# A change to a kernel

A Trainium2 kernel in raw Bass. Each change is traced through the code before it is run; then its result is given, and at the end why.

## The inputs

From the reference program:

~~~python
kernel_name = 'mk_recurrent_d1_jaxref_r8_5aaa19'
_drawn_inputs = setup_inputs
def setup_inputs(seed: int=0):
    np.random.seed(seed)
    _w = jnp.asarray
    def _L0_attn_setup():
        import jax, jax.numpy as jnp
        import numpy as np
        KEY_DIM = 128
        SCALE = KEY_DIM ** (-0.5)
        key = jax.random.key(seed)
        k1, k2, k3, k4 = jax.random.split(key, 4)
        B, S, E = (4, 256, 128)
        x = jax.random.normal(k1, (B, S, E), dtype=jnp.float32)
        WQ = jax.random.normal(k2, (KEY_DIM, E), dtype=jnp.float32) * E ** (-0.5)
        WK = jax.random.normal(k3, (KEY_DIM, E), dtype=jnp.float32) * E ** (-0.5)
        WV = jax.random.normal(k4, (KEY_DIM, E), dtype=jnp.float32) * E ** (-0.5)
        return {'x': x, 'WQ': WQ, 'WK': WK, 'WV': WV}
    _L0_attn_in = _L0_attn_setup()
    def _L0_ffn_setup():
        import jax, jax.numpy as jnp
        import numpy as np
        EPS = 1e-06
        N_EXPERTS = 8
        def _rms_norm(x, scale, eps=EPS):
            mean_sq = jnp.mean(x.astype(jnp.float32) ** 2, axis=-1, keepdims=True)
            s = scale.astype(jnp.float32) * jax.lax.rsqrt(mean_sq + eps)
            return x * s.astype(x.dtype)
        def _dist2(x, y):
            nx = jnp.sum(x ** 2, axis=-1)[..., :, None]
            ny = jnp.sum(y ** 2, axis=-1)[..., None, :]
            return nx + ny - 2.0 * (x @ y.T)
        key = jax.random.key(seed)
        ks = jax.random.split(key, 5)
        dim, hidden, E = (128, 256, N_EXPERTS)
        x = jax.random.normal(ks[0], (4, 256, dim), dtype=jnp.float32)
        scale = jnp.ones((dim,), dtype=jnp.float32)
        centroids = jax.random.normal(ks[1], (E, dim), dtype=jnp.float32)
        up_w = jax.random.normal(ks[2], (E, dim, hidden * 2), dtype=jnp.float32) * dim ** (-0.5)
        down_w = jax.random.normal(ks[3], (E, hidden, dim), dtype=jnp.float32) * hidden ** (-0.5)
        return {'x': x, 'scale': scale, 'centroids': centroids, 'up_w': up_w, 'down_w': down_w}
    _L0_ffn_in = _L0_ffn_setup()
    _d = {'L0_attn_x': _L0_attn_in['x'], 'L0_attn_WQ': _L0_attn_in['WQ'], 'L0_attn_WK': _L0_attn_in['WK'], 'L0_attn_WV': _L0_attn_in['WV'], 'L0_ffn_scale': _L0_ffn_in['scale'], 'L0_ffn_centroids': _L0_ffn_in['centroids'], 'L0_ffn_up_w': _L0_ffn_in['up_w'], 'L0_ffn_down_w': _L0_ffn_in['down_w']}
    _x0 = _d['L0_attn_x']
    _d['L0_attn_x'] = jax.random.normal(jax.random.fold_in(jax.random.key(seed), 1), (4, 512, 128), dtype=_x0.dtype)
    del _x0
    return _d
def setup_inputs(seed=0):
    import zlib
    import numpy as np
    out = dict(_drawn_inputs(seed))
    spreads = {'L0_ffn_scale': (1.0, 0.2)}
    factors = {}
    for name, (base, spread) in spreads.items():
        noise = np.random.default_rng([zlib.crc32(name.encode()), seed]).standard_normal(out[name].shape)
        drawn = base * np.exp(spread * noise) if base else spread * noise
        out[name] = jnp.asarray(drawn.astype(out[name].dtype))
    for name, factor in factors.items():
        out[name] = (out[name] * factor).astype(out[name].dtype)
    return out
~~~

## The kernel

This version passes the check below. Parts that the changes do not touch are left out, as marked.

~~~python
import concourse.bass as bass
from concourse import mybir
from contextlib import ExitStack
F32 = mybir.dt.float32
BF16 = mybir.dt.bfloat16
I32 = mybir.dt.int32
ALU = mybir.AluOpType
ACT = mybir.ActivationFunctionType
AX = mybir.AxisListType
P = 128
MASKED = -1e30
MAX_FLOOR = -1e29
LN_EPS = 1e-5
RMS_EPS = 1e-6
def build(nc, x_in, wq_in, wk_in, wv_in, scale_in, cent_in, up_in, down_in, out, xf_dram, gate_dram):
    B, S, D = x_in.shape
    E = cent_in.shape[0]
    H = down_in.shape[1]
    H2 = 2 * H
    T = B * S
    NT = T // P
    TB = S // P
    HC = H // P
    PAIRS = NT + E - 1
    PAIR_COLS = -(-PAIRS // 4) * 4
    LAG = E - 1
    SCALE = float(D) ** -0.5
    ROW = D + 1
# ... lines 29 to 34 left out
    with ExitStack() as ctx:
        def sb(name, shape, dt=F32):
            return ctx.enter_context(nc.sbuf_tensor(name, shape, dt))
        def sem(name):
            return ctx.enter_context(nc.semaphore(name))
        bank = [ctx.enter_context(nc.psum_tensor(f"bank{n}", [P, 512], F32)) for n in range(8)]
# ... lines 41 to 82 left out
        mixT = sb("mixT", [P, 4, P])
        attn = sb("attn", [P, NT, D])
        centT_scaled = sb("centT_scaled", [P, E])
        centT_sq = sb("centT_sq", [P, E])
# ... lines 87 to 124 left out
        gate = sb("gate", [P, NT, D])
        gate_tok = sb("gate_tok", [P, NT, D])
        x_loaded = [sem(f"x_loaded{b}") for b in range(B)]
        qk_loaded, v_loaded, small_loaded = sem("qk_loaded"), sem("v_loaded"), sem("small_loaded")
# ... lines 129 to 131 left out
        zeroed, ident_made, consts_made = sem("zeroed"), sem("ident_made"), sem("consts_made")
        stat_step, rad_ready, root_ready, stats_ready = (
            sem(n) for n in ("stat_step", "rad_ready", "root_ready", "stats_ready"))
        xn_ready, xf_ready = sem("xn_ready"), sem("xf_ready")
        xf_stored = [sem(f"xf_stored{b}") for b in range(B)]
        weights_psum, weights_ready = sem("weights_psum"), sem("weights_ready")
        norms_psum = sem("norms_psum")
        xnT_psum, xnT_ready = sem("xnT_psum"), sem("xnT_ready")
        xs_ready, xs_norm_ready, xs_norm_ready_2 = sem("xs_ready"), sem("xs_norm_ready"), sem("xs_norm_ready_2")
        zT_psum, zT_ready = sem("zT_psum"), [sem(f"zT_ready{b}") for b in range(B)]
        dist_psum = sem("dist_psum")
        score_psum, pen_ready, masked_ready, max_ready, prob_ready = (
            sem(n) for n in ("score_psum", "pen_ready", "masked_ready", "max_ready", "prob_ready"))
        probT_psum, probT_ready = sem("probT_psum"), sem("probT_ready")
        mixT_psum, mixT_ready = sem("mixT_psum"), sem("mixT_ready")
        attn_psum, attn_ready, row_inv_ready = sem("attn_psum"), sem("attn_ready"), sem("row_inv_ready")
        route_step, onehot_ready, rank_psum = sem("route_step"), sem("onehot_ready"), sem("rank_psum")
        hot_ready, order_psum, order_ready, pairs_ready = (
            sem(n) for n in ("hot_ready", "order_psum", "order_ready", "pairs_ready"))
        gathered = [sem(f"gathered{t}") for t in range(NT)]
        scattered = sem("scattered")
        mixed_begun = sem("mixed_begun")
        rowsT_psum, rowsT_ready, up_cur_ready, up_psum, silu_ready, hidT_ready = (
            sem(n) for n in ("rowsT_psum", "rowsT_ready", "up_cur_ready", "up_psum", "silu_ready", "hidT_ready"))
        down_psum, mixed_ready, gate_ready = sem("down_psum"), sem("mixed_ready"), sem("gate_ready")
        gates_loaded = [sem(f"gates_loaded{b}") for b in range(B)]
        result_ready = [sem(f"result_ready{b}") for b in range(B + 1)]
        prod_ready, stored = sem("prod_ready"), sem("stored")
        xnT_bank = bank[0:4]
        zT_bank = [bank[4], bank[5], bank[6], bank[5]]
        route_bank = bank[7]
        dist_ps = route_bank[:, 0:NT * 16].rearrange("p (i c) -> p i c", c=16)
        norm_ps = bank[6][:, 256:256 + E]
        rank_ps = route_bank[:, 0:E * NT]
        count_ps = route_bank[:, E * NT:2 * E * NT]
        order_ps = route_bank[:, 256:256 + 2 * NT]
        score_bank = bank[0:3]
        probT_bank = bank[3:5]
        mixT_bank, attn_bank = [bank[5], bank[7]], bank[6]
        last_attn_bank = bank[1]
        up_bank = bank[0:2]
        rowsT_bank = [bank[7], bank[2]]
        down_bank = bank[3:5]
        EARLY = 2 * TB
        def mix_bank(n):
            return mixT_bank[n % 2 if n >= EARLY else 0]
        def width(q):
            return (q + 1) * P
        GATE_LAG = LAG + 3
        STEPS = range(-4, NT + GATE_LAG)
        DRAIN = {-3: EARLY + 1, 0: EARLY + 2, 1: EARLY + 3, 3: EARLY + 4}
        assert EARLY % 3 == 2
        RESUME = {PAIRS - 1: EARLY, PAIRS: EARLY + 1}
        CHUNK = 4
        assert PAIRS <= PAIR_COLS and PAIR_COLS % CHUNK == 0 and CHUNK == TB
        def exists(p):
            return 0 <= p < PAIRS
        def load_numbers(eng, table, name, c, per_pair, most):
            regs = [eng.alloc_register(f"{name}{c * CHUNK + i // per_pair}_{i % per_pair}")
                    for i in range(CHUNK * per_pair)]
            eng.load(regs, table[0:1, c * CHUNK * per_pair:(c + 1) * CHUNK * per_pair])
            return [eng.snap(r, donate=True, min_val=0, max_val=most[i % per_pair]) for i, r in enumerate(regs)]
        def tile_at(t, tile):
            return t[:, bass.ds(tile, 1), :].rearrange("p a d -> p (a d)")
        block = ctx.enter_context(nc.Block())
        @block.sync
        def _(sp):
            for b in range(B):
                sp.dma_start(x[:, b * TB:(b + 1) * TB, :], x_tiles[:, b * TB:(b + 1) * TB, :]
                             ).then_inc(x_loaded[b], 16)
            sp.dma_start(wq[:, :], wq_in).then_inc(qk_loaded, 16)
            sp.dma_start(wk[:, :], wk_in).then_inc(qk_loaded, 16)
            sp.dma_start(cent[:, :], cent_in).then_inc(small_loaded, 16)
            sp.dma_start(scale[:, :], scale_in.rearrange("(p a) -> p a", a=1)).then_inc(small_loaded, 16)
            sp.dma_start(wv[:, :], wv_in).then_inc(v_loaded, 16)
            sp.dma_start(scale_row[:, :], scale_in.rearrange("(a d) -> a d", a=1).broadcast_to([P, D])
                         ).then_inc(scale_row_loaded, 16)
            sp.dma_start(up[:, :].rearrange("p (e n) -> p e n", e=E), up_in.rearrange("e d h -> d e h")
                         ).then_inc(up_loaded, 16)
            sp.dma_start(down[:, :].rearrange("p (e c n) -> p e c n", e=E, c=HC),
                         down_in.rearrange("e (c p) d -> p e c d", p=P)).then_inc(down_loaded, 16)
            for b in range(B):
                sp.wait_ge(xf_ready, (b + 1) * (TB + 1))
                sp.dma_start(xf_tiles[:, b * TB:(b + 1) * TB, :], xf[:, b * TB:(b + 1) * TB, :]
                             ).then_inc(xf_stored[b], 16)
            sp.wait_ge(scattered, 16 * NT)
            for b in range(B):
                sp.dma_start(gate_tok[:, b * TB:(b + 1) * TB, :], gate_tiles[:, b * TB:(b + 1) * TB, :]
                             ).then_inc(gates_loaded[b], 16)
            for b, (first, end) in enumerate([(b * TB, (b + 1) * TB) for b in range(B - 1)] + [(NT - TB, NT - 1), (NT - 1, NT)]):
                sp.wait_ge(result_ready[b], 1)
                sp.dma_start(out_tiles[:, first:end, :], gate_tok[:, first:end, :]).then_inc(stored, 16)
            sp.wait_ge(stored, 16 * (B + 1))
        @block.gpsimd
        def _(pool):
            g = nc.gpsimd
# ... lines 228 to 231 left out
            g.memset(ones[:, :], 1.0).then_inc(zeroed, 1)
            pool.wait_ge(zeroed, 5)
            g.affine_select(out=ident[:, :], in_=ident[:, :], compare_op=ALU.not_equal, fill=1.0, base=0,
                            pattern=[[-1, P]], channel_multiplier=1).then_inc(ident_made, 1)
# ... lines 236 to 245 left out
            def count(dst, pattern, base, lanes):
                g.iota(dst, pattern=pattern, base=base, channel_multiplier=lanes,
                       allow_small_or_imprecise_dtypes=True).then_inc(consts_made, 1)
            count(expert_no[:, :, :], [[1, E], [0, NT]], -E, 0)
            count(lane_no[:, :, :], [[1, P], [0, NT]], 0, 0)
            count(tile_no[:, :, :], [[1, NT], [0, NT]], 0, 0)
            count(token_no[:, 0, :], [[P, NT]], 0, 0)
            count(token_no[:, 1, :], [[0, NT]], 0, 1)
            count(pair_no[:, :, :], [[1, PAIR_COLS], [0, E]], 0, 0)
            count(pair_expert[:, :, :], [[0, PAIR_COLS], [1, E]], 0, 0)
            count(lane_col[:, :], [[0, 1]], 0, 1)
            pool.wait_ge(scale_row_loaded, 16)
            for b in range(B):
                tiles = slice(b * TB, (b + 1) * TB)
                pool.wait_ge(xn_ready, (b + 1) * TB)
                g.tensor_tensor(xs[:, tiles, :], xn[:, tiles, :],
                                scale_row[:, :].unsqueeze(1).broadcast_to([P, TB, D]), ALU.mult
                                ).then_inc(xs_ready, 1)
            pool.wait_ge(stats_ready, 1)
            for b in range(B):
                for i in range(b * TB, (b + 1) * TB):
                    g.tensor_scalar(xf[:, i, 0:D], xn[:, i, :], rroot[:, 1, i:i + 1], 1.0, ALU.mult, ALU.mult
                                    ).then_inc(xf_ready, 1)
                g.tensor_copy(xf[:, b * TB:(b + 1) * TB, D:ROW],
                              root[:, 1, b * TB:(b + 1) * TB].unsqueeze(2)).then_inc(xf_ready, 1)
            for b in range(B):
                pool.wait_ge(xf_stored[b], 16)
            pool.wait_ge(order_ready, 1)
            AHEAD = 3
            for t in range(NT + AHEAD):
                if t < NT:
                    g.indirect_dma_start(rows[:, t, :], None, xf_dram,
                                         bass.IndirectOffsetOnAxis(token_of[:, t:t + 1], 0)
                                         ).then_inc(gathered[t], 16)
                if t >= AHEAD:
                    u = t - AHEAD
                    pool.wait_ge(gathered[u], 16)
                    g.tensor_scalar(mixed[:, u, :], rows[:, u, 0:D], rows[:, u, D:ROW], 1.0, ALU.mult, ALU.mult
                                    ).then_inc(mixed_begun, 1)
            for t in range(NT):
                pool.wait_ge(gate_ready, t + 1)
                g.indirect_dma_start(gate_dram, bass.IndirectOffsetOnAxis(token_of[:, t:t + 1], 0),
                                     gate[:, t, :], None).then_inc(scattered, 16)
            pool.wait_ge(attn_ready, 1)
            pool.wait_ge(gates_loaded[0], 16)
            g.tensor_tensor(gate_tok[:, 0:TB, :], attn[:, 0:TB, :], gate_tok[:, 0:TB, :], ALU.mult).then_inc(prod_ready, 1)
            pool.wait_ge(prod_ready, 1)
            g.tensor_tensor(gate_tok[:, 0:TB, :], gate_tok[:, 0:TB, :], x[:, 0:TB, :], ALU.add).then_inc(result_ready[0], 1)
        @block.scalar
        def _(act):
            a = nc.scalar
            def load_table(func):
                a.activation(table_test[:, :], ones[:, 0:1], func).then_inc(tables_loaded, 1)
            def copy_z(b):
                act.wait_ge(zT_psum, b + 1)
                a.activation(zT[:, b * S:(b + 1) * S], zT_bank[b][:, :], ACT.Copy).then_inc(zT_ready[b], 1)
            def copy_probT(n):
                b, q = divmod(n, TB)
                act.wait_ge(probT_psum, n + 1)
                if b >= 2:
                    act.wait_ge(mixT_psum, n - 2 * TB + 1)
                a.activation(probT[:, b % 2, 0:q + 1, q * P:(q + 1) * P],
                                     probT_bank[n % 2][:, 0:width(q)].rearrange("p (j c) -> p j c", c=P),
                                     ACT.Copy).then_inc(probT_ready, 1)
            def copy_mix(n):
                act.wait_ge(mixT_psum, n + 1)
                if n >= 4:
                    act.wait_ge(attn_psum, n - 3)
                a.activation(mixT[:, n % 4, :], mix_bank(n)[:, 0:P], ACT.Copy).then_inc(mixT_ready, 1)
            act.wait_ge(zeroed, 5)
            load_table(ACT.Sqrt)
            def square_roots(k, row, tiles):
                act.wait_ge(rad_ready, k)
                a.activation(root[:, row, tiles], rad[:, row, tiles], ACT.Sqrt).then_inc(root_ready, 1)
            square_roots(1, 0, slice(0, NT // 2))
            act.wait_ge(weights_psum, 3)
            act.wait_ge(small_loaded, 32)
            a.activation(centT_scaled[:, :], bank[6][:, 0:E], ACT.Identity, bias=0.0,
                         scale=scale[:, 0:1]).then_inc(weights_ready, 1)
            a.activation(centT_sq[:, :], bank[6][:, 0:E], ACT.Square).then_inc(weights_ready, 1)
            a.activation(qk[:, :], bank[4][:, 0:D], ACT.Copy).then_inc(weights_ready, 1)
            a.activation(wvT[:, :], bank[5][:, 0:D], ACT.Copy).then_inc(weights_ready, 1)
            def copy_xT(b):
                act.wait_ge(xnT_psum, b + 1)
                a.activation(xnT[:, b * S:(b + 1) * S], xnT_bank[b][:, :], ACT.Copy).then_inc(xnT_ready, 1)
            def norms(b):
                act.wait_ge(xs_ready, b + 1)
                for i in range(b * TB, (b + 1) * TB):
                    if i >= 2:
                        act.wait_ge(xs_norm_ready, i - 1)
                    a.activation(xs_sq[:, i % 2, :], xs[:, i, :], ACT.Square, accum_out=xs_norm[:, i:i + 1]
                                 ).then_inc(xs_norm_ready, 1)
            copy_xT(0)
            square_roots(2, 0, slice(NT // 2, NT))
            copy_xT(1)
            square_roots(3, 1, slice(0, NT))
            norms(0)
            copy_xT(2)
# ... lines 344 to 348 left out
            def exponentiate(n):
                w = width(n % TB)
                act.wait_ge(max_ready, n + 1)
                a.activation(prob[:, n % 4, 0:w], prob[:, n % 4, 0:w], ACT.Exp, bias=neg_max[:, n:n + 1],
                             scale=SCALE, accum_out=row_sum[:, n:n + 1]).then_inc(prob_ready, 1)
            def attend(n, first, end):
                if first <= n - 5 < end:
                    copy_mix(n - 5)
                if first <= n - 3 < end:
                    copy_probT(n - 3)
                if first <= n - 1 < end:
                    exponentiate(n - 1)
            for n in range(EARLY + 1):
                if n == 1:
                    copy_z(1)
                if n == 4:
                    copy_z(2)
                    copy_z(3)
                attend(n, 0, EARLY)
            act.wait_ge(tables_loaded, 2)
            def step(n):
                if n in DRAIN:
                    attend(DRAIN[n], 0, EARLY)
                if n % TB == 0 and 0 <= n + TB < NT:
                    c = (n + TB) // TB
                    act.wait_ge(rowsT_psum, c + 1)
                    a.activation(rowsT[:, c * TB:(c + 1) * TB, :], rowsT_bank[c % 2][:, :].rearrange("p (i c) -> p i c", c=P),
                                 ACT.Identity, bias=0.0, scale=scale[:, 0:1]).then_inc(rowsT_ready, 1)
                t = n
                if exists(t):
                    act.wait_ge(up_psum, t + 1)
                    if t >= 2:
                        act.wait_ge(hidT_ready, t - 1)
                    a.activation(silu_g[:, t % 2, :, :], up_bank[t % 2][:, H:H2].rearrange("p (c i) -> p c i", c=HC),
                                 ACT.Silu).then_inc(silu_ready, 1)
                t = n - GATE_LAG
                if 0 <= t < NT:
                    act.wait_ge(mixed_ready, t + LAG + 1)
                    a.activation(gate[:, t, :], mixed[:, t, :], ACT.Silu).then_inc(gate_ready, 1)
# ... lines 388 to 392 left out
            load_table(ACT.Exp)
            for n in range(EARLY, NT + 5):
                attend(n, EARLY, NT)
        @block.vector
        def _(dve):
            v = nc.vector
            steps = [0]
            def link(ins, meanwhile=None):
                steps[0] += 1
                done = steps[0]
                ins.then_inc(stat_step, 1)
                if meanwhile:
                    meanwhile()
                dve.wait_ge(stat_step, done)
            def moments(i):
                if i % TB == 0:
                    dve.wait_ge(x_loaded[i // TB], 16)
                return v.bn_stats(bn[:, i, :], x[:, i, :])
            s_ = {n: t[:, :] for n, t in st.items()}
            def deviations(half, meanwhile):
                tiles = slice(half * NT // 2, (half + 1) * NT // 2)
                h = {n: t[:, tiles] for n, t in st.items()}
                mean_e, m2_e, mean_o, m2_o = (bn[:, tiles, c] for c in (1, 2, 4, 5))
                v.tensor_tensor(h["sum"], mean_e, mean_o, ALU.add)
                v.tensor_tensor(h["m2"], m2_e, m2_o, ALU.add)
                link(v.tensor_tensor(h["dif"], mean_e, mean_o, ALU.subtract), lambda: meanwhile[0]())
                link(v.tensor_tensor(h["dsq"], h["dif"], h["dif"], ALU.mult), lambda: meanwhile[1]())
                link(v.scalar_tensor_tensor(out=h["ssq"], in0=h["dsq"], scalar=D / 4, in1=h["m2"],
                                            op0=ALU.mult, op1=ALU.add), lambda: meanwhile[2]())
                v.tensor_scalar(rad[:, 0, tiles], h["ssq"], 1.0 / D, LN_EPS, ALU.mult, ALU.add).then_inc(rad_ready, 1)
                v.tensor_scalar(h["mean"], h["sum"], 0.5, None, ALU.mult)
            def invert_root(half):
                tiles = slice(half * NT // 2, (half + 1) * NT // 2)
                dve.wait_ge(root_ready, half + 1)
                return v.reciprocal(rroot[:, 0, tiles], root[:, 0, tiles])
            def normalise(i):
                v.tensor_scalar(xn[:, i, :], x[:, i, :], st["mean"][:, i:i + 1], rroot[:, 0, i:i + 1],
                                ALU.subtract, ALU.mult).then_inc(xn_ready, 1)
# ... lines 431 to 445 left out
            link(v.tensor_tensor(s_["ratio"], s_["var"], s_["inv"], ALU.mult), lambda: normalise(8))
            v.tensor_scalar(rad[:, 1, :], s_["ratio"], RMS_EPS, None, ALU.add).then_inc(rad_ready, 1)
            for i in range(9, NT):
                normalise(i)
# ... lines 450 to 452 left out
            def over_tiles(ap):
                return ap.unsqueeze(2).broadcast_to([P, E, NT])
            def over_experts(ap):
                return ap.unsqueeze(1).broadcast_to([P, E, NT])
            def norms(b):
                dve.wait_ge(xs_ready, b + 1)
                for i in range(b * TB, (b + 1) * TB):
                    if i >= 2 * TB + 2:
                        dve.wait_ge(xs_norm_ready_2, i - 2 * TB - 1)
                    v.tensor_tensor_reduce(xs_sq[:, 2 + i % 2, :], xs[:, i, :], xs[:, i, :], 1.0, 0.0, ALU.mult, ALU.add,
                                           xs_norm[:, i:i + 1]).then_inc(xs_norm_ready_2, 1)
            def choose_experts():
# ... lines 465 to 469 left out
                dve.wait_ge(norms_psum, 1)
                link(v.tensor_tensor(rt["norms"][:, :, :], over_experts(nx[:, :]), over_tiles(norm_ps), ALU.add))
                dve.wait_ge(dist_psum, 1)
                link(v.scalar_tensor_tensor(out=rt["dot"][:, :, :],
                                            in0=dist_ps[:, :, 0:E].rearrange("p i e -> p e i"), scalar=-2.0,
                                            in1=over_experts(rroot[:, 1, :]), op0=ALU.mult, op1=ALU.mult))
                link(v.tensor_tensor(rt["dist"][:, :, :], rt["norms"][:, :, :], rt["dot"][:, :, :], ALU.add))
                link(v.tensor_reduce(dmin[:, :], rt["dist"][:, :, :].rearrange("p e i -> p i e"), AX.X, ALU.min),
                     lambda: mask_zeros(0))
# ... lines 479 to 485 left out
            def hot_lanes():
                v.tensor_tensor(hot_lane[:, :, :], place_parts_bf[:, 0, :].unsqueeze(1).broadcast_to([P, P, NT]),
                                lane_no[:, :, :], ALU.is_equal).then_inc(hot_ready, 1)
            def place_tokens():
                flat = "p e i -> p (e i)"
                dve.wait_ge(rank_psum, 1)
                link(v.tensor_tensor_scan(rt["cum"][:, :, :].rearrange(flat), carry_on[:, :, :].rearrange(flat),
                                          count_ps, 0.0, ALU.mult, ALU.add), lambda: negate_max(1))
                link(v.tensor_tensor_scan(run[:, 1:E + 1], ones[:, 0:E], rt["cum"][:, :, NT - 1], 0.0,
                                          ALU.mult, ALU.add))
                link(v.tensor_tensor(rt["base"][:, :, :], over_tiles(run[:, 0:E]), rt["cum"][:, :, :], ALU.add),
                     lambda: mask_zeros(2))
                link(v.tensor_tensor(rt["full"][:, :, :].rearrange(flat), rt["base"][:, :, :].rearrange(flat),
                                     rank_ps, ALU.add))
                link(v.tensor_tensor(rt["pick"][:, :, :], rt["full"][:, :, :], onehot[:, :, :], ALU.mult),
                     lambda: find_max(2))
                with nc.allow_low_precision(reason="places are whole numbers below 2^24"):
                    link(v.tensor_reduce(place[:, :], rt["pick"][:, :, :].rearrange("p e i -> p i e"), AX.X, ALU.add))
                v.tensor_scalar(place_parts[:, 1, :], place[:, :], 7, None, ALU.logical_shift_right)
                link(v.tensor_scalar(place_parts[:, 0, :], place[:, :], P - 1, None, ALU.bitwise_and),
# ... lines 506 to 512 left out
            def read_order():
                dve.wait_ge(order_psum, 1)
                with nc.allow_low_precision(reason="tokens are whole numbers below 2^24"):
                    v.tensor_reduce(token_of[:, :], order_ps.rearrange("p (c a) -> p a c", c=2), AX.X, ALU.add
                                    ).then_inc(order_ready, 1)
            def list_pairs(n):
                start, end = run[:, 0:E], run[:, 1:E + 1]
                v.tensor_copy(run_i[:, 0, :], start)
                v.tensor_tensor(used[:, :], end, start, ALU.is_gt)
                link(v.tensor_scalar(run_i[:, 1, :], end, float(P - 1), None, ALU.add), lambda: mask_zeros(n))
                link(v.tensor_scalar(run_i[:, :, :], run_i[:, :, :], 7, None, ALU.logical_shift_right),
                     lambda: negate_max(n - 1))
                link(v.tensor_tensor(run_tiles[:, :], run_i[:, 1, :], run_i[:, 0, :], ALU.subtract), lambda: find_max(n))
                link(v.tensor_tensor(pairs_of[:, :], run_tiles[:, :], used[:, :], ALU.mult))
                link(v.tensor_tensor_scan(pairs_end[:, :], ones[:, 0:E], pairs_of[:, :], 0.0, ALU.mult, ALU.add))
                link(v.tensor_tensor(pairs_start[:, :], pairs_end[:, :], pairs_of[:, :], ALU.subtract))
                v.tensor_tensor(shift[:, :], run_i[:, 0, :], pairs_start[:, :], ALU.subtract)
            def list_pairs_2(n):
                shape = [P, PAIR_COLS, E]
                link(v.tensor_tensor(ended[:, :, :], pairs_end[:, :].unsqueeze(1).broadcast_to(shape),
                                     pair_no[:, :, :], ALU.is_le), lambda: mask_zeros(n))
                with nc.allow_low_precision(reason="experts and tiles are whole numbers below 2^8"):
                    link(v.tensor_reduce(expert_f[:, :], ended[:, :, :], AX.X, ALU.add), lambda: negate_max(n - 1))
                v.tensor_scalar(expert_c[:, :], expert_f[:, :], float(E - 1), None, ALU.min)
                link(v.tensor_tensor(chosen[:, :, :], expert_f[:, :].unsqueeze(2).broadcast_to(shape),
                                     pair_expert[:, :, :], ALU.is_equal), lambda: find_max(n))
                link(v.tensor_tensor(chosen_shift[:, :, :], chosen[:, :, :], shift[:, :].unsqueeze(1).broadcast_to(shape),
                                     ALU.mult))
                link(v.tensor_reduce(pair_shift[:, :], chosen_shift[:, :, :], AX.X, ALU.add))
            def list_pairs_3(n):
                shape = [P, PAIR_COLS, E]
                link(v.tensor_tensor(tile_f[:, :], pair_shift[:, :], pair_no[:, :, 0], ALU.add), lambda: mask_zeros(n))
                link(v.tensor_scalar(tile_f[:, :], tile_f[:, :], float(NT - 1), None, ALU.min), lambda: negate_max(n - 1))
                numbers = pair_numbers[:, :].rearrange("p (n k) -> p n k", k=3)
# ... lines 547 to 549 left out
                v.engine_nop().then_inc(pairs_ready, 1)
                link(v.tensor_scalar(row_place[:, :], tile_f[:, :], float(P), lane_col[:, 0:1], ALU.mult, ALU.add),
                     lambda: find_max(n))
                link(v.tensor_tensor(passed[:, :, :], row_place[:, :].unsqueeze(2).broadcast_to(shape),
                                     run[:, 1:E + 1].unsqueeze(1).broadcast_to(shape), ALU.is_ge), lambda: negate_max(n))
                with nc.allow_low_precision(reason="experts are whole numbers below 2^8"):
                    link(v.tensor_reduce(row_expert[:, :], passed[:, :, :], AX.X, ALU.add))
                link(v.tensor_tensor(pair_mask[:, :], row_expert[:, :], expert_f[:, :], ALU.is_equal))
            def mask_zeros(n):
                w = width(n % TB)
                dve.wait_ge(score_psum, n + 1)
                if n >= 2:
                    dve.wait_ge(masked_ready, n - 1)
                v.tensor_scalar(pen[:, n % 2, 0:w], score_bank[n % 3][:, 0:w], 0.0, MASKED,
                                ALU.is_equal, ALU.mult).then_inc(pen_ready, 1)
            def find_max(n):
                w = width(n % TB)
                dve.wait_ge(pen_ready, n + 1)
                if n >= 4:
                    dve.wait_ge(probT_psum, n - 3)
                v.tensor_tensor_reduce(prob[:, n % 4, 0:w], score_bank[n % 3][:, 0:w], pen[:, n % 2, 0:w],
                                       1.0, MASKED, ALU.add, ALU.max, row_max[:, n:n + 1]
                                       ).then_inc(masked_ready, 1)
            def negate_max(n):
                dve.wait_ge(masked_ready, n + 1)
                v.tensor_scalar(neg_max[:, n:n + 1], row_max[:, n:n + 1], MAX_FLOOR, -SCALE,
                                ALU.max, ALU.mult).then_inc(max_ready, 1)
            def finish_attention(b):
                tiles = slice(b * TB, (b + 1) * TB)
                dve.wait_ge(prob_ready, (b + 1) * TB)
                v.reciprocal(row_inv[:, tiles], row_sum[:, tiles]).then_inc(row_inv_ready, 1)
                dve.wait_ge(row_inv_ready, b + 1)
                dve.wait_ge(attn_psum, (b + 1) * TB)
                v.tensor_tensor(attn[:, tiles, :], attn_bank[:, :].rearrange("p (i d) -> p i d", d=D),
                                row_inv[:, tiles].unsqueeze(2).broadcast_to([P, TB, D]), ALU.mult
                                ).then_inc(attn_ready, 1)
            def attend(n, first, end):
                if n < end:
                    mask_zeros(n)
                if first < n <= end and n != TB * 2:
                    negate_max(n - 1)
                if n < end:
                    find_max(n)
                if n - 5 >= first and (n - 5) % TB == TB - 1 and n - 5 < NT - 1:
                    finish_attention((n - 5) // TB)
# ... lines 595 to 599 left out
            find_max(1)
            place_tokens()
            mask_zeros(3)
            find_max(3)
            read_order()
            negate_max(3)
            attend(4, 4, EARLY)
            list_pairs(5)
            list_pairs_2(6)
            list_pairs_3(7)
            attend(EARLY, 0, EARLY)
            up_starts, tiles = [], []
            def step(n):
                t = n + 2
                if exists(t):
                    if t % CHUNK == 0:
                        numbers = load_numbers(dve, pair_numbers, "number", t // CHUNK, 3,
                                               [NT - 1, (E - 1) * H2, (E - 1) * H])
                        tiles.extend(numbers[0::3])
                        up_starts.extend(numbers[1::3])
                    if t >= 3:
                        dve.wait_ge(up_psum, t - 2)
                    else:
                        dve.wait_ge(up_loaded, 16)
                    v.tensor_copy(up_cur[:, t % 3, :], up[:, bass.ds(up_starts[t], H2)]).then_inc(up_cur_ready, 1)
                t = n
                if exists(t):
                    dve.wait_ge(silu_ready, t + 1)
                    if t >= 3:
                        dve.wait_ge(down_psum, t - 2)
                    v.tensor_tensor(hidT[:, t % 3, :, :], up_bank[t % 2][:, 0:H].rearrange("p (c i) -> p c i", c=HC),
                                    silu_g[:, t % 2, :, :], ALU.mult).then_inc(hidT_ready, 1)
                t = n - 2
                if exists(t):
                    dve.wait_ge(down_psum, t + 1)
                    dve.wait_ge(mixed_begun, min(t, NT - 1) + 1)
                    if t >= 1:
                        dve.wait_ge(mixed_ready, t)
                    v.scalar_tensor_tensor(out=tile_at(mixed, tiles[t]), in0=down_bank[t % 2][:, 0:D],
                                           scalar=pair_mask[:, t:t + 1], in1=tile_at(mixed, tiles[t]),
                                           op0=ALU.mult, op1=ALU.add).then_inc(mixed_ready, 1)
                if n in DRAIN:
                    attend(DRAIN[n], 0, EARLY)
                if n - 1 in RESUME:
                    attend(RESUME[n - 1], EARLY, NT)
            for n in STEPS:
                step(n)
            for n in range(EARLY + 2, NT + 1):
                attend(n, EARLY, NT)
            def add_gated(tiles, gates, done):
                dve.wait_ge(gates, 16)
                link(v.tensor_tensor(gate_tok[:, tiles, :], attn[:, tiles, :], gate_tok[:, tiles, :], ALU.mult))
                v.tensor_tensor(gate_tok[:, tiles, :], gate_tok[:, tiles, :], x[:, tiles, :], ALU.add).then_inc(done, 1)
            for b in range(1, B - 1):
                dve.wait_ge(attn_ready, b + 1)
                add_gated(slice(b * TB, (b + 1) * TB), gates_loaded[b], result_ready[b])
            most, last = slice(NT - TB, NT - 1), NT - 1
            dve.wait_ge(prob_ready, NT)
            link(v.reciprocal(row_inv[:, NT - TB:NT], row_sum[:, NT - TB:NT]))
            dve.wait_ge(attn_psum, NT - 1)
            link(v.tensor_tensor(attn[:, most, :], attn_bank[:, 0:(TB - 1) * D].rearrange("p (i d) -> p i d", d=D),
                                 row_inv[:, most].unsqueeze(2).broadcast_to([P, TB - 1, D]), ALU.mult))
            add_gated(most, gates_loaded[B - 1], result_ready[B - 1])
            dve.wait_ge(attn_psum, NT)
            link(v.scalar_tensor_tensor(out=gate_tok[:, last, :], in0=last_attn_bank[:, 0:D], scalar=row_inv[:, last:NT],
                                        in1=gate_tok[:, last, :], op0=ALU.mult, op1=ALU.mult))
            v.tensor_tensor(gate_tok[:, last, :], gate_tok[:, last, :], x[:, last, :], ALU.add).then_inc(result_ready[B], 1)
        @block.tensor
        def _(pe):
            m = nc.tensor
            def keep_busy(turns):
                with pe.Fori(0, turns) as _:
                    for _ in range(8):
                        m.matmul(bank[7][:, 0:P], ident_bf[:, :], ident_bf[:, :], start=True, stop=True)
            pe.wait_ge(ident_made, 3)
            keep_busy(4)
            pe.wait_ge(small_loaded, 32)
            m.transpose(bank[6][:, 0:E], cent[:, :], ident[0:E, 0:E]).then_inc(weights_psum, 1)
            pe.wait_ge(qk_loaded, 32)
            m.matmul(bank[4][:, 0:D], wq[:, :], wk[:, :], start=True, stop=True).then_inc(weights_psum, 1)
            pe.wait_ge(v_loaded, 16)
            m.transpose(bank[5][:, 0:D], wv[:, :], ident[:, :]).then_inc(weights_psum, 1)
            keep_busy(1)
            def transpose_tokens(b):
                for i in range(TB):
                    pe.wait_ge(xn_ready, b * TB + i + 1)
                    last = m.transpose(xnT_bank[b][:, i * P:(i + 1) * P], xn[:, b * TB + i, :], ident[:, :])
                last.then_inc(xnT_psum, 1)
            def project_queries(b):
                pe.wait_ge(xnT_ready, b + 1)
                if b == 0:
                    pe.wait_ge(weights_ready, 4)
                m.matmul(zT_bank[b][:, :], qk[:, :], xnT[:, b * S:(b + 1) * S], start=True, stop=True
                         ).then_inc(zT_psum, 1)
            def distances(b):
                pe.wait_ge(xnT_ready, b + 1)
                if b == 0:
                    pe.wait_ge(weights_ready, 4)
                for i in range(b * TB, (b + 1) * TB):
                    last = m.matmul(dist_ps[:, i, 0:E], xnT[:, i * P:(i + 1) * P], centT_scaled[:, :], start=True, stop=True)
                if b == B - 1:
                    last.then_inc(dist_psum, 1)
# ... lines 702 to 712 left out
            def rank_tokens():
                pe.wait_ge(onehot_ready, 1)
                hot = onehot[:, :, :].rearrange("p e i -> p (e i)")
                m.matmul(rank_ps, not_before[:, :], hot, start=True, stop=True)
                m.matmul(count_ps, ones_bf[:, :], hot, start=True, stop=True).then_inc(rank_psum, 1)
            def invert_order():
                pe.wait_ge(hot_ready, 2)
                for i in range(NT):
                    last = m.matmul(order_ps, hot_lane[:, :, i], hot_val[:, :, :, i].rearrange("p c a -> p (c a)"),
                                    start=(i == 0), stop=(i == NT - 1))
                last.then_inc(order_psum, 1)
            def scores(n):
                b, q = divmod(n, TB)
                w = width(q)
                if n >= 3:
                    pe.wait_ge(masked_ready, n - 2)
                if q == 0:
                    pe.wait_ge(zT_ready[b], 1)
                m.matmul(score_bank[n % 3][:, 0:w], zT[:, n * P:(n + 1) * P], xnT[:, b * S:b * S + w],
                         start=True, stop=False)
                m.matmul(score_bank[n % 3][:, w - P:w], ident_bf[:, :], causal[:, :], start=False, stop=True
                         ).then_inc(score_psum, 1)
            def transpose_prob(n):
                pe.wait_ge(prob_ready, n + 1)
                if n >= 2:
                    pe.wait_ge(probT_ready, n - 1)
                for j in range(n % TB + 1):
                    last = m.transpose(probT_bank[n % 2][:, j * P:(j + 1) * P], prob[:, n % 4, j * P:(j + 1) * P],
                                       ident[:, :])
                last.then_inc(probT_psum, 1)
            def mix_tokens(n):
                b, q = divmod(n, TB)
                pe.wait_ge(probT_ready, n + 1)
                apart = 1 if n < EARLY else 2
                if n >= apart:
                    pe.wait_ge(mixT_ready, n - apart + 1)
                for j in range(q + 1):
                    last = m.matmul(mix_bank(n)[:, 0:P], xn[:, b * TB + j, :], probT[:, b % 2, j, q * P:(q + 1) * P],
                                    start=(j == 0), stop=(j == q))
                last.then_inc(mixT_psum, 1)
            def project_values(n):
                b, q = divmod(n, TB)
                pe.wait_ge(mixT_ready, n + 1)
                if q == 0 and b >= 1:
                    pe.wait_ge(attn_ready, b)
                m.matmul(last_attn_bank[:, 0:D] if n == NT - 1 else attn_bank[:, q * D:(q + 1) * D],
                         mixT[:, n % 4, :], wvT[:, :], start=True, stop=True).then_inc(attn_psum, 1)
            def attend(n, first, end):
                if n < end:
                    if n == first > 0:
                        pe.wait_ge(rowsT_ready, NT // TB)
                    if n == first + 1 > 1:
                        pe.wait_ge(hidT_ready, PAIRS)
                    scores(n)
                if first <= n - 3 < end:
                    if n - 3 == first > 0:
                        pe.wait_ge(mixed_ready, PAIRS)
                    transpose_prob(n - 3)
                if first <= n - 4 < end:
                    mix_tokens(n - 4)
                if first <= n - 5 < end:
                    project_values(n - 5)
            pe.wait_ge(consts_made, 2)
            scores(0)
            scores(1)
            pe.wait_ge(xnT_ready, B)
            scores(2)
            rank_tokens()
            attend(3, 0, EARLY)
            project_queries(2)
            pe.wait_ge(zT_ready[1], 1)
            project_queries(3)
            invert_order()
            pe.wait_ge(zT_ready[2], 1)
            pe.wait_ge(zT_ready[3], 1)
            for n in range(4, EARLY):
                attend(n, 0, EARLY)
            attend(EARLY, 0, EARLY)
            pe.wait_ge(order_ready, 1)
            pe.wait_ge(pairs_ready, 1)
            pe.wait_ge(down_loaded, 16)
            pe.wait_ge(masked_ready, EARLY)
            tiles, down_starts = [], []
            def step(n):
                if n % TB == 0 and 0 <= n + TB < NT:
                    c = (n + TB) // TB
                    if c >= 2:
                        pe.wait_ge(rowsT_ready, c - 1)
                    for i in range(TB):
                        pe.wait_ge(gathered[c * TB + i], 16)
                        last = m.transpose(rowsT_bank[c % 2][:, i * P:(i + 1) * P], rows[:, c * TB + i, 0:D], ident[:, :])
                    last.then_inc(rowsT_psum, 1)
                t = n
                if exists(t):
                    pe.wait_ge(rowsT_ready, min(t, NT - 1) // TB + 1)
                    pe.wait_ge(up_cur_ready, t + 1)
                    if t >= 2:
                        pe.wait_ge(hidT_ready, t - 1)
                    for c in range(H2 // P):
                        last = m.matmul(up_bank[t % 2][:, c * P:(c + 1) * P], up_cur[:, t % 3, c * P:(c + 1) * P],
                                        tile_at(rowsT, tiles[t]), start=True, stop=True)
                    last.then_inc(up_psum, 1)
                if n in RESUME:
                    attend(RESUME[n], EARLY, NT)
                t = n + 2
                if exists(t) and t % CHUNK == 0:
                    numbers = load_numbers(pe, pair_numbers, "number", t // CHUNK, 3, [NT - 1, (E - 1) * H2, (E - 1) * H])
                    tiles.extend(numbers[0::3])
                    down_starts.extend(numbers[2::3])
                t = n - 2
                if exists(t):
                    pe.wait_ge(hidT_ready, t + 1)
                    if t < 2:
                        pe.wait_ge(probT_ready, EARLY)
                    else:
                        pe.wait_ge(mixed_ready, t - 1)
                    for c in range(HC):
                        last = m.matmul(down_bank[t % 2][:, 0:D], hidT[:, t % 3, c, :],
                                        down[:, bass.ds(down_starts[t] + c * D, D)], start=(c == 0), stop=(c == HC - 1))
                    last.then_inc(down_psum, 1)
                if n in DRAIN:
                    attend(DRAIN[n], 0, EARLY)
            for n in STEPS:
                step(n)
            for n in range(EARLY + 2, NT + 5):
                attend(n, EARLY, NT)
_INS = ["L0_attn_x", "L0_attn_WQ", "L0_attn_WK", "L0_attn_WV",
        "L0_ffn_scale", "L0_ffn_centroids", "L0_ffn_up_w", "L0_ffn_down_w"]
def kernel(**inputs):
    import numpy as _np
    import concourse.bacc as _bacc
    from concourse import mybir as _mybir
    from concourse.bass_utils import run_bass_kernel_spmd as _run
    nc = _bacc.Bacc("TRN2", target_bir_lowering=False, num_devices=1)
    arrays, args = {}, []
    for name in _INS:
        a = _np.ascontiguousarray(inputs[name])
        arrays[f"in_{name}_dram"] = a
        args.append(nc.dram_tensor(f"in_{name}_dram", a.shape, _mybir.dt.from_np(a.dtype), kind="ExternalInput").ap())
    batch, seq, dim = inputs["L0_attn_x"].shape
    out = nc.dram_tensor("out_0_dram", (batch, seq, dim), _mybir.dt.float32, kind="ExternalOutput").ap()
    xf_dram = nc.dram_tensor("xf_dram", (batch * seq, dim + 1), _mybir.dt.float32).ap()
    gate_dram = nc.dram_tensor("gate_dram", (batch * seq, dim), _mybir.dt.float32).ap()
    build(nc, *args, out, xf_dram, gate_dram)
    r = _run(nc, [arrays], core_ids=[0])
    return r.results[0]["out_0_dram"]
~~~

## The check

Each version is built for the chip and then run in the instruction-level simulator with its race detector on. The run must end, and the outputs must be finite and agree with the reference within bounds. A version can fail by a data race, a semaphore race, a deadlock, NaN or inf, wrong values, a read of memory that it has not written, or a refusal by the build. The simulator fills memory that was never written with NaN and refuses most reads of bytes that still belong to an earlier tile.

## Change 1, to the kernel above

~~~diff
--- before.py
+++ after.py
@@ -172,7 +172,8 @@
         up_bank = bank[0:2]
         rowsT_bank = [bank[7], bank[2]]
         down_bank = bank[3:5]
-        EARLY = 2 * TB
+        POOL_BATCHES = 2
+        EARLY = 11
         def mix_bank(n):
             return mixT_bank[n % 2 if n >= EARLY else 0]
         def width(q):
@@ -181,7 +182,6 @@
         STEPS = range(-4, NT + GATE_LAG)
         DRAIN = {-3: EARLY + 1, 0: EARLY + 2, 1: EARLY + 3, 3: EARLY + 4}
         assert EARLY % 3 == 2
-        RESUME = {PAIRS - 1: EARLY, PAIRS: EARLY + 1}
         CHUNK = 4
         assert PAIRS <= PAIR_COLS and PAIR_COLS % CHUNK == 0 and CHUNK == TB
         def exists(p):
@@ -286,11 +286,15 @@
                 pool.wait_ge(gate_ready, t + 1)
                 g.indirect_dma_start(gate_dram, bass.IndirectOffsetOnAxis(token_of[:, t:t + 1], 0),
                                      gate[:, t, :], None).then_inc(scattered, 16)
-            pool.wait_ge(attn_ready, 1)
-            pool.wait_ge(gates_loaded[0], 16)
-            g.tensor_tensor(gate_tok[:, 0:TB, :], attn[:, 0:TB, :], gate_tok[:, 0:TB, :], ALU.mult).then_inc(prod_ready, 1)
-            pool.wait_ge(prod_ready, 1)
-            g.tensor_tensor(gate_tok[:, 0:TB, :], gate_tok[:, 0:TB, :], x[:, 0:TB, :], ALU.add).then_inc(result_ready[0], 1)
+            for b in range(POOL_BATCHES):
+                tiles = slice(b * TB, (b + 1) * TB)
+                pool.wait_ge(attn_ready, b + 1)
+                pool.wait_ge(gates_loaded[b], 16)
+                g.tensor_tensor(gate_tok[:, tiles, :], attn[:, tiles, :], gate_tok[:, tiles, :], ALU.mult
+                                ).then_inc(prod_ready, 1)
+                pool.wait_ge(prod_ready, b + 1)
+                g.tensor_tensor(gate_tok[:, tiles, :], gate_tok[:, tiles, :], x[:, tiles, :], ALU.add
+                                ).then_inc(result_ready[b], 1)
         @block.scalar
         def _(act):
             a = nc.scalar
@@ -640,17 +644,15 @@
                                            op0=ALU.mult, op1=ALU.add).then_inc(mixed_ready, 1)
                 if n in DRAIN:
                     attend(DRAIN[n], 0, EARLY)
-                if n - 1 in RESUME:
-                    attend(RESUME[n - 1], EARLY, NT)
             for n in STEPS:
                 step(n)
-            for n in range(EARLY + 2, NT + 1):
+            for n in range(EARLY, NT + 1):
                 attend(n, EARLY, NT)
             def add_gated(tiles, gates, done):
                 dve.wait_ge(gates, 16)
                 link(v.tensor_tensor(gate_tok[:, tiles, :], attn[:, tiles, :], gate_tok[:, tiles, :], ALU.mult))
                 v.tensor_tensor(gate_tok[:, tiles, :], gate_tok[:, tiles, :], x[:, tiles, :], ALU.add).then_inc(done, 1)
-            for b in range(1, B - 1):
+            for b in range(POOL_BATCHES, B - 1):
                 dve.wait_ge(attn_ready, b + 1)
                 add_gated(slice(b * TB, (b + 1) * TB), gates_loaded[b], result_ready[b])
             most, last = slice(NT - TB, NT - 1), NT - 1
@@ -812,8 +814,8 @@
                         last = m.matmul(up_bank[t % 2][:, c * P:(c + 1) * P], up_cur[:, t % 3, c * P:(c + 1) * P],
                                         tile_at(rowsT, tiles[t]), start=True, stop=True)
                     last.then_inc(up_psum, 1)
-                if n in RESUME:
-                    attend(RESUME[n], EARLY, NT)
+                if n == PAIRS - 1:
+                    attend(EARLY, EARLY, NT)
                 t = n + 2
                 if exists(t) and t % CHUNK == 0:
                     numbers = load_numbers(pe, pair_numbers, "number", t // CHUNK, 3, [NT - 1, (E - 1) * H2, (E - 1) * H])
@@ -834,7 +836,7 @@
                     attend(DRAIN[n], 0, EARLY)
             for n in STEPS:
                 step(n)
-            for n in range(EARLY + 2, NT + 5):
+            for n in range(EARLY + 1, NT + 5):
                 attend(n, EARLY, NT)
 _INS = ["L0_attn_x", "L0_attn_WQ", "L0_attn_WK", "L0_attn_WV",
         "L0_ffn_scale", "L0_ffn_centroids", "L0_ffn_up_w", "L0_ffn_down_w"]
~~~

### Trace

1. The diff, hunk by hunk.
 - Constants: `EARLY` goes from `2 * TB` = 8 to 11, and `POOL_BATCHES = 2` is new. `EARLY` feeds `mix_bank`, `DRAIN`, `attend` bounds and several waits.
 - `RESUME` is removed.
 - GpSimd tail: batches 0 and 1 instead of batch 0; touches `attn`, `gate_tok`, `x`, `prod_ready`, `result_ready[0..1]`.
 - Vector `step`: the `RESUME` call goes, and the closing loop becomes `range(EARLY, NT + 1)`.
 - Vector `add_gated` loop: `range(POOL_BATCHES, B - 1)`, so only batch 2.
 - Tensor `step`: `attend(EARLY, EARLY, NT)` at `n == PAIRS - 1`; the closing loop starts at `EARLY + 1`.

2. Numbers. x is (4, 512, 128), so B=4, S=512, NT=16, TB=4, E=8, PAIRS=23, GATE_LAG=10, and STEPS run from -4 to 25. `EARLY % 3` is 11 % 3 = 2, so that assertion holds. `DRAIN` becomes {-3: 12, 0: 13, 1: 14, 3: 15}. Every use of `RESUME` in the printed lines is removed with its definition, so no undefined name is left.

3. GpSimd tail. Does GpSimd see legal operands? `attn`, `gate_tok` and `x` are all made by `sb` or used as SBUF tiles, so no PSUM is touched. The product of batch 1 waits `attn_ready` 2 and `gates_loaded[1]`. Its add waits `prod_ready` 2, which only the second product can complete, because the first has already been waited for at 1. The sync queue waits `result_ready[b]` 1 for b=0..4: GpSimd gives 0 and 1, Vector gives 2, 3 and 4. Each has exactly one writer.

4. Tensor schedule for the early tiles. The printed loop is `for n in range(4, EARLY): attend(n, 0, EARLY)`, now n=4..10, then `attend(EARLY, 0, EARLY)`, n=11, then the four `DRAIN` calls 12..15. At n=8 the new call runs `scores(8)`: `pe.wait_ge(masked_ready, n - 2)` is 6, and `zT_ready[2]` is met. It writes bank 2, last read by `find_max(5)`, whose increment is the sixth. That is ordered. At n=15 `project_values(10)` runs, so tiles 0..10 are covered on this engine.

5. Scalar schedule. `for n in range(EARLY + 1): ... attend(n, 0, EARLY)` gives n=0..11, and `exponentiate(n - 1)` runs for tiles 0..10. `exponentiate(8)` waits `act.wait_ge(max_ready, n + 1)`, that is 9. Only `negate_max` increments `max_ready`.

6. Vector schedule for the early tiles. Which calls mask tiles 8, 9 and 10? The printed calls after the left-out lines are `find_max(1)`, `place_tokens()` (with `find_max(2)`), `mask_zeros(3)`, `find_max(3)`, `read_order()`, `negate_max(3)`, `attend(4, 4, EARLY)`, `list_pairs(5)`, `list_pairs_2(6)`, `list_pairs_3(7)`, and then directly `attend(EARLY, 0, EARLY)`. There is no loop over n here; each list function masks exactly the tile passed to it. With EARLY=8 the next tile after 7 was the end, so nothing was missing. With EARLY=11 the jump goes from 7 to 11.

7. Running that jump. `attend(11, 0, 11)`: `if n < end` is false, so no mask. `if first < n <= end and n != TB * 2` is 0 < 11 <= 11 and 11 != 8, true, so `negate_max(10)` runs. Its first line is `dve.wait_ge(masked_ready, n + 1)`, that is 11. The increments of `masked_ready` come only from `find_max`, which runs on this same Vector queue. Calls issued up to here are tiles 0 to 7, eight in all, if the left-out lines hold tile 0. The value is 8, and 11 is wanted.

8. Could left-out lines make up the difference? Parts of `choose_experts`, `place_tokens` and `list_pairs_3`, and the lines before `find_max(1)`, are not shown. They are untouched by the diff and served EARLY=8, where the tile numbers passed in are fixed at 0 to 7. For `find_max(8)` to sit there it would need `pen_ready` 9 and scores of tile 8 in its bank, but `scores(8)` first waits `masked_ready` 6, which is met only around tile 5. Only the left-out part of `list_pairs_3`, near its `pairs_ready` line and ahead of `find_max(n)` for tile 7, comes late enough. A count above 8 at this point would also make the passing waits on `masked_ready` for later tiles meet too early. The printed sequence therefore decides: the wait is not met.

9. Can another engine release Vector? No other engine increments `masked_ready`. The Vector engine issues from one in-order stream with this wait at its head, and the later `find_max` calls stand behind it, in the closing loop (`attend(11, EARLY, NT)` onward) and after `step`. So Vector stops permanently, and it does not depend on timing.

10. What the others do meanwhile. Scalar reaches `attend(9, 0, 11)` and stops at `exponentiate(8)`, as `max_ready` has counted 8 (tiles 0..7). Tensor passes `attend(8)`, and at n=9 does `scores(9)`, with `masked_ready` 7 met, `transpose_prob(6)` and `mix_tokens(5)`. Then `project_values(4)` has q=0, b=1 and runs `pe.wait_ge(attn_ready, b)`, that is 1. That increment comes from `finish_attention(0)`, which runs in Vector `attend` when n-5 = 3, so n=8. The call with n=8 existed only as `attend(EARLY, ...)` under the old value, and is now never made: n=11 gives n-5 = 6, and 6 % 4 is 2. This is a second missing piece, and it blocks Tensor as well.

11. Is anything met earlier, such as a race? The new early accesses before the stop are `scores(8)` into bank 2 and `scores(9)` into bank 0, ordered by `masked_ready` 6 and 7 after the reads of `find_max(5)` and `find_max(6)`. The masks of the same tiles come earlier, since `find_max` waits `pen_ready`. `mix_tokens(4)` and `mix_tokens(5)` write bank 5, last read as z of batch 3; `pe.wait_ge(zT_ready[3], 1)` precedes the loop, and `mixT_ready` guards the reuse. The Trainium skill's PSUM page says to guard by bank and quadrant, and these waits do so. `order_ps` and `rank_ps` in bank 7 are not used by the early mix, since `mix_bank` gives index 0 for n < 11.

12. The rest, briefly. The late part would be consistent: Vector `attend(11..16, 11, 16)` masks 11 to 15 and `finish_attention(2)` comes at n=16; `finish_attention(1)` comes at n=12 in `DRAIN[-3]`, ahead of `project_values(8)` at `DRAIN[0]`. These are never reached.

13. Weighing. No build-time fault shows: all operands keep their shapes, and no new buffer is added. The only fault met, and it is certain on every schedule, is Vector waiting for `masked_ready` 11 that only its own later instructions could supply, with Scalar and Tensor held behind it. The forecast is a deadlock in the simulator; no output is written.

Verdict before the run: it deadlocks (chance of passing: 3 in 100).

### Result

The version deadlocked.

~~~text
DeadlockException: Deadlock detected!
simulate(): machine quiescent with 19 timeline(s) still parked — deadlock:
  Core 0: DVE waits for an instruction of its own.
  The program has branches, so an instruction said to be still to come may never run.
  Core 0: DVE is stuck at I-825 (TensorScalarPtr, kernel.py:579): masked_ready (Sem140) is 8 and must be >= 11. DVE I-2504 (ISA, kernel.py:574) would add 1, but comes 172 instructions after this wait, on the same engine; 4 more instructions would add to it.
  Core 0: PE is stuck at I-1553 (Matmult, kernel.py:760): attn_ready (Sem148) is 0 and must be >= 1. DVE I-830 (TensorTensor, kernel.py:587) would add 1, but comes 3 instructions after I-825, where DVE is stuck; 1 more in
~~~

## Trying a fix

Steps 6, 7 and 10 found it: `masked_ready` 8 against 11 at line 579 is `negate_max(10)`, and `attn_ready` 0 against 1 at line 760 lacks `finish_attention(0)`. Vector needs `attend` 8, 9 and 10 before `attend(EARLY, 0, EARLY)`.

~~~diff
--- before.py
+++ after.py
@@ -612,5 +612,6 @@
             list_pairs_2(6)
             list_pairs_3(7)
-            attend(EARLY, 0, EARLY)
+            for n in range(2 * TB, EARLY + 1):
+                attend(n, 0, EARLY)
             up_starts, tiles = [], []
             def step(n):
~~~

Tiles 8 to 10 get mask and maximum, lifting `masked_ready` to 11. `n != TB * 2` keeps tile 7 from being negated twice, and n=8 runs `finish_attention(0)` after Tensor's `project_values(3)`. The risk is a cycle: `find_max(10)` needs `probT_psum` 7, which Tensor supplies at n=9 before it waits for `attn_ready`. `DRAIN` then serves tiles up to 10. Left-out lines that assume EARLY=8 remain a small risk. Chance of passing: 90 in 100.

The patched version passed the check.

The run confirms that the added Vector calls cure the fault; the patched version was not run on a chip. Both missing pieces come from that one loop, so no run tested either alone. No part of the change is given up, and the only waits added are those inside the three new `attend` calls.

## Why change 1 failed

The deciding rule comes from the code: a wait cannot be met by increments that stand behind it on its own queue, and a wait on another engine stays unmet when the call that signals it is never issued and no other increment can come first. The `attn_ready` increment that the message names stands in `finish_attention(1)`. That call wants `attn_psum` 8, which needs Tensor work behind Tensor's own stop, and `row_inv_ready` 2, which cannot be reached without `finish_attention(0)`.

Before the change, `EARLY = 2 * TB` protected these lines. The hand-written calls ended at tile 7, and the closing `attend(EARLY, 0, EARLY)` was `attend(8, 0, 8)`, which skipped `negate_max` and reached `finish_attention(0)`.

A chip would hang too; not run there.

The trace in hindsight. The forecast of a deadlock was right. Steps 6 and 7 decided it, and step 10 correctly placed Tensor's stop.

Step 12 is false: "The late part would be consistent". With `finish_attention(0)` missing, `project_values(8)` would want `attn_ready` 2 with at most 1 given by then, and the Vector wait for batch 2 wants 3 where only two increments exist. The patched version issues that call at n=8.

Step 13 is false in "The only fault met": step 10's missing `finish_attention(0)` is a second one.

Step 11 is false in "last read as z of batch 3": before `mix_tokens(4)`, bank 5 was last read by `copy_mix(3)`.

Steps 7 and 8 leaned on left-out lines for tile 0 and against extra tiles; the reported value of `masked_ready` settles both.

To carry over. When a loop bound such as `EARLY` changes, count on each engine which tiles are actually issued, hand-written calls included, and check that every wait's target and every per-batch finishing call can still be reached: ahead of the wait when both are on one queue, and, when they are on two, without first needing anything that stands behind the wait.
